# Spline-weight FFN, state-space scan and routed top-8 mixture-of-experts layer

A Trainium2 kernel in raw Bass, and a series of changes to it. Each change is traced through the code, then its result is given.

The kernel runs five blocks in turn: `block_a` prepares the inputs of the scan, `block_b0` and `block_b` build spline weights and run the dense layer beside the scan, `block_c` normalises, routes and scatters rows by expert, and `block_d` runs the experts. In `block_c` each of four batches passes from vector to scalar to tensor and back, and gpsimd scatters 32 groups of rows per batch into `rows_d`. In `block_d`, 160 tiles of 128 rows go through four `rows` buffers and four weight slots, with `meta` giving each tile its row base, current slot, load slot and expert column. Each engine has its own program, and counted semaphores with explicit `wait_ge` lines order them. The sync engine loads rows and weights ahead, and gpsimd adds each finished tile into `out` one DMA at a time.

## The inputs

The reference program's inputs, by name, type and shape:

~~~text
x: float32 [4, 512, 512]
ctx_1024: float32 [4, 512, 256]
L0_xattn_Wq: float32 [128, 256]
L0_xattn_bq: float32 [128]
L0_xattn_Wk: float32 [128, 256]
L0_xattn_bk: float32 [128]
L0_ffn_gate_cp: float32 [8134]
L0_ffn_up_cp: float32 [8134]
L0_ffn_down_cp: float32 [8134]
L1_xattn_in_proj_w: float32 [512, 256]
L1_xattn_conv_w: float32 [512, 1, 4]
L1_xattn_conv_b: float32 [512]
L1_xattn_x_proj_w: float32 [48, 512]
L1_xattn_dt_proj_w: float32 [512, 16]
L1_xattn_dt_proj_b: float32 [512]
L1_xattn_A_log: float32 [512, 16]
L1_xattn_D: float32 [512]
L1_ffn_gate_kernel: float32 [512, 32]
L1_ffn_gate_proj: float32 [32, 512, 192]
L1_ffn_up_proj: float32 [32, 512, 192]
L1_ffn_down_proj: float32 [32, 192, 512]
~~~

## The kernel

This version passes the check below. Parts that the changes do not touch are left out, as marked.

~~~python
from contextlib import ExitStack
import numpy as np
import concourse.bass as bass
from concourse import mybir
ds = bass.ds
F32 = mybir.dt.float32
F32R = mybir.dt.float32r
U8, I32, U32 = mybir.dt.uint8, mybir.dt.int32, mybir.dt.uint32
ALU = mybir.AluOpType
ACT = mybir.ActivationFunctionType
AX = mybir.AxisListType.X
P = 128
NB, L, D = 4, 512, 512
DC = 256
KC = D // P
LT = L // P
NT = NB * LT
DK = 128
DI, NS, R, TAPS = 512, 16, 16, 4
INTER = 2048
NE, M, TOPK = 32, 192, 8
EPS = 1e-5
NCTRL = max(16, int(INTER * D / 128.9))
GW = 2 * P
NG = INTER // GW
IPAD = INTER + L
ROW = D + NE + 1
REGION = NB * L + P
NTILE = -(-(NB * L * TOPK // P + NE - 1) // 4) * 4
NMETA = NTILE + 4
NW4, AHEAD = 4, 3
BASE, NEW, SRC, DST, CUR, COL = range(6)
def spline_constants():
# ... lines 34 to 63 left out
def build(nc, a):
    ctx = ExitStack()
    def dram(name, shape):
        return nc.dram_tensor(name, shape, F32).ap()
# ... lines 68 to 70 left out
    with ctx:
        X = ctx.enter_context(nc.sbuf_tensor("X", [P, NT, D], F32))
        ident = ctx.enter_context(nc.sbuf_tensor("ident", [P, P], F32))
        negA = ctx.enter_context(nc.sbuf_tensor("negA", [P, KC, NS], F32))
        bank = [ctx.enter_context(nc.psum_tensor(f"bank{i}", [P, 512], F32)) for i in range(8)]
        block_a(nc, a, X, ident, negA, bank, dt_d, dtu_d, du_d, bc_d)
        with ExitStack() as s:
            hT = s.enter_context(nc.sbuf_tensor("hT", [P, KC, NB * L], F32))
            Rt = [s.enter_context(nc.sbuf_tensor(f"R{n}", [P, IPAD], F32)) for n in ("gate", "up", "down")]
            powers = s.enter_context(nc.sbuf_tensor("powers", [P, KC, 2, P], F32))
            block_b0(nc, a, X, ident, bank, hT, Rt, powers)
            block_b(nc, a, X, negA, bank, hT, Rt, powers, dt_d, dtu_d, du_d, bc_d, y_d)
        meta = ctx.enter_context(nc.sbuf_tensor("meta", [1, 6, NMETA], I32))
        block_c(nc, a, X, ident, bank, meta, y_d, rows_d)
        block_d(nc, a, ident, bank, meta, rows_d)
def mem(nc, s, block_name):
    def sb(name, shape, dt=F32):
        return s.enter_context(nc.sbuf_tensor(f"{block_name}_{name}", shape, dt))
    def sem(name):
        return s.enter_context(nc.semaphore(f"{block_name}_{name}"))
    return sb, sem
def block_a(nc, a, X, ident, negA, bank, dt_d, dtu_d, du_d, bc_d):
    with ExitStack() as s:
# ... lines 94 to 110 left out
        dtv, dtu, du = (sb(n, [P, KC, L]) for n in ("dtv", "dtu", "du"))
        ld_x, ld_w, ld_ctx = sem("ld_x"), sem("ld_w"), sem("ld_ctx")
        qk_ps, qk_sb = sem("qk_ps"), sem("qk_sb")
        in_ps, conv_seed, conv_step, conv_done, u_done = (sem(n) for n in ("in_ps", "conv_seed", "conv_step", "conv_done", "u_done"))
        passed = sem("passed")
        ln_var, ln_root = sem("ln_var"), sem("ln_root")
        ln_step, xn_done, xT_ps, xT_sb = sem("ln_step"), sem("xn_done"), sem("xT_ps"), sem("xT_sb")
# ... lines 118 to 123 left out
        NW = 13
        @block.sync
        def _(sp):
            for dst, name in ((ident[:, :], "ident"), (wqT[:, :, :], "wqT"), (wkT[:, :, :], "wkT"), (bq[:, :], "bq"),
                              (bk[:, :], "bk"), (inwT[:, :, :], "inwT"), (convw[:, :, :], "convw"),
                              (convb[:, :], "convb"), (xpT[:, :, :], "xpT"), (dpT[:, :], "dpT"), (dpb[:, :], "dpb"),
                              (Dp[:, :], "Dp"), (alog[:, :, :], "alog")):
                sp.dma_start(dst, a[name]).then_inc(ld_w, 16)
            for b in range(NB):
                sp.dma_start(X[:, b * LT:(b + 1) * LT, :], a["x"][b].rearrange("(t p) n -> p t n", p=P)).then_inc(ld_x, 16)
            with sp.Fori(0, NB) as b:
                sp.wait_ge(in_ps, b * 4)
                sp.dma_start(ctxT[:, :, :], a["ctxT"][ds(b, 1)].rearrange("o p c l -> p (o c) l")).then_inc(ld_ctx, 16)
                for wait, dst, src in ((xd_sb, bc_d[ds(b, 1)].rearrange("o n l -> (o n) l"), xdbl[R:R + 2 * NS, :]),
                                       (dt_done, dt_d[ds(b, 1)].rearrange("o k p l -> p (o k) l"), dtv[:, :, :]),
                                       (du_done, du_d[ds(b, 1)].rearrange("o k p l -> p (o k) l"), du[:, :, :]),
                                       (dtu_done, dtu_d[ds(b, 1)].rearrange("o k p l -> p (o k) l"), dtu[:, :, :])):
                    sp.wait_ge(wait, b + 1)
                    sp.dma_start(dst, src).then_inc(stored, 16)
            sp.wait_ge(stored, NB * 64)
        @block.tensor
        def _(pe):
            pe.wait_ge(ld_w, 16 * NW)
            with pe.Fori(0, NB) as b:
                pe.wait_ge(ld_ctx, b * 16 + 16)
# ... lines 149 to 188 left out
        def _(act):
            act.wait_ge(ld_w, 16 * NW)
            act.activation(alog[:, :, :], alog[:, :, :], ACT.Exp).then_inc(negA_exp, 1)
            with act.Fori(0, NB) as b:
# ... lines 193 to 229 left out
        def _(v):
# ... lines 231 to 233 left out
            with v.Fori(0, NB) as b:
# ... lines 235 to 237 left out
                v.wait_ge(ln_step, b * 3 + 1)
                v.sem_inc(passed)
                for t in range(LT):
                    i = v.bn_aggr(mv[:, t, :], st[:, t, :])
# ... lines 242 to 293 left out
        def _(g):
            with g.Fori(0, NB) as b:
                g.wait_ge(sp_ln, b)
                g.wait_ge(sp_fix, b)
                g.wait_ge(sp_exp, b + 1)
                g.sem_inc(passed)
                g.tensor_scalar(one[:, :, :], ex[:, :, :], 1.0, None, ALU.add).then_inc(sp_one, 1)
                g.wait_ge(dt_done, b + 1)
                g.wait_ge(u_done, b * 4 + 4)
                g.wait_ge(stored, b * 64)
                g.tensor_tensor(dtu[:, :, :], dtv[:, :, :], u[:, :, :], ALU.mult).then_inc(dtu_done, 1)
# ... lines 305 to 317 left out
def ln_root(act, rstd, stats, root, n):
    act.wait_ge(stats, 4 * n + 3)
    act.activation(rstd[:, :], rstd[:, :], ACT.Sqrt).then_inc(root, 1)
def ln_tile(v, X, t, mv, rstd, out):
    mean, scale = (c.rearrange("p o -> p o") for c in (mv[:, ds(t, 1), 0], rstd[:, ds(t, 1)]))
    return v.tensor_scalar(out, X[:, ds(t, 1), :].rearrange("p o n -> p (o n)"), mean, scale, ALU.subtract, ALU.mult)
# ... lines 324 to 332 left out
        def _(sp):
            sp.dma_start(table[:, :], a["table"]).then_inc(ld, 16)
            sp.dma_start(powers[:, :, :, :], a["powers"]).then_inc(ld, 16)
            for n, name in enumerate(("gate", "up", "down")):
                for q in range(4):
                    sp.dma_start(Rt[n][q:P:4, :], a["taps_" + name]).then_inc(ld, 16)
        @block.gpsimd
        def _(g):
            g.wait_ge(ld, 16 * 14)
            for n in range(3):
                g.tensor_tensor(Rt[n][:, :], Rt[n][:, :], table[:, :], ALU.mult).then_inc(r_done, 1)
            g.wait_ge(r_done, 3)
        @block.vector
        def _(v):
            ln_statistics(v, X, st, mv, rstd, stats, root, 0)
            with v.Fori(0, NT // 2) as pair:
                for j in range(2):
                    v.wait_ge(tr, pair * 2)
                    ln_tile(v, X, pair * 2 + j, mv, rstd, xn[:, j, :]).then_inc(xn_done, 1)
        @block.tensor
        def _(pe):
            with pe.Fori(0, NT // 2) as pair:
                for j in range(2):
                    pe.wait_ge(xn_done, pair * 2 + j + 1)
                    pe.wait_ge(hT_done, pair * 2)
                    for k in range(KC):
                        mm = pe.transpose(bank[j][:, k * P:(k + 1) * P], xn[:, j, k * P:(k + 1) * P], ident[:, :])
                    mm.then_inc(tr, 1)
        @block.scalar
        def _(act):
            ln_root(act, rstd, stats, root, 0)
            with act.Fori(0, NT // 2) as pair:
                for j in range(2):
                    act.wait_ge(tr, pair * 2 + j + 1)
                    act.activation(hT[:, :, ds((pair * 2 + j) * P, P)], bank[j][:, :].rearrange("p (k l) -> p k l", k=KC), ACT.Copy).then_inc(hT_done, 1)
def block_b(nc, a, X, negA, bank, hT, Rt, powers, dt_d, dtu_d, du_d, bc_d, y_d):
    with ExitStack() as s:
        sb, sem = mem(nc, s, "B")
        G, U = [bank[0], bank[2]], [bank[1], bank[3]]
# ... lines 372 to 380 left out
        NR, NQ = 3, 2
# ... lines 382 to 385 left out
        g_ps, u_ps, sil_done, inter_done, y_ps, add_done = (sem(n) for n in ("g_ps", "u_ps", "sil_done", "inter_done", "y_ps", "add_done"))
        passed = sem("passed")
        w_ps, w_first, w_done = sem("w_ps"), sem("w_first"), sem("w_done")
        dA_done, dBu_done, s_done, prod_done, yac_done, stored = (sem(n) for n in ("dA_done", "dBu_done", "s_done", "prod_done", "yac_done", "stored"))
        block = s.enter_context(nc.Block())
        NU = 6
        IT = 8 * 8
        def w_unit(unit, buf):
            if unit < 4:
                w = (Wg, Wu)[unit // 2][buf]
                return w[:, 2 * (unit % 2):2 * (unit % 2) + 2, :].rearrange("p c i -> p (c i)")
            return Wd[buf][:, unit - 4, :]
        def unit_order():
            return {(4 * h + 1 + unit // 2, unit % 2): (1 - h, unit) for h in range(2) for unit in range(NU)}
        UNITS = unit_order()
        COUNT = {k: n for n, k in enumerate(sorted(UNITS))}
        @block.sync
        def _(sp):
            sp.dma_start(words[0][:, :], a["masks"][0]).then_inc(ld_msk[0], 16)
            with sp.Fori(0, NB) as b:
                sp.wait_ge(s_done, b * IT)
                sp.dma_start(dtv[:, :, :], dt_d[ds(b, 1)].rearrange("o k p l -> p (o k) l")).then_inc(ld_dt, 16)
                sp.dma_start(dtu[:, :, :], dtu_d[ds(b, 1)].rearrange("o k p l -> p (o k) l")).then_inc(ld_dt, 16)
                for j in range(8):
                    if j >= 2:
                        sp.wait_ge(prod_done, b * IT + 8 * (j - 1))
                    else:
                        sp.wait_ge(prod_done, b * IT)
                    for m, t in ((0, Bb), (NS, Cb)):
                        src = bc_d[ds(b, 1), m + 2 * j:m + 2 * j + 2, :].rearrange("o n l -> o (n l)").broadcast_to([P, 2 * L])
                        sp.dma_start(t[j % 2][:, :, :].rearrange("p n l -> p (n l)"), src).then_inc(ld_bc[j % 2], 16)
                    if j == 0:
                        sp.wait_ge(stored, b * 16)
                        sp.dma_start(yac[:, :, :], du_d[ds(b, 1)].rearrange("o k p l -> p (o k) l")).then_inc(ld_yac, 16)
                        sp.wait_ge(w_done, b * 2 * NU + NU)
                        sp.dma_start(words[1][:, :], a["masks"][ds(b * 2 + 1, 1)].rearrange("o p n -> (o p) n")).then_inc(ld_msk[1], 16)
                    if j == 4:
                        sp.dma_start(words[0][:, :], a["masks"][ds(b * 2 + 2, 1)].rearrange("o p n -> (o p) n")).then_inc(ld_msk[0], 16)
                sp.wait_ge(yac_done, b * IT + IT)
                sp.dma_start(y_d[ds(b, 1)].rearrange("o k p l -> p (o k) l"), yac[:, :, :]).then_inc(stored, 16)
            sp.wait_ge(stored, NB * 16)
        def pe_unit(pe, unit, buf, b, done):
            pe.wait_ge(w_done, done)
            col = b * L + buf * GW if buf else b * L
            for ab, ps in enumerate((WA, WB)):
                if unit < 4:
# ... lines 432 to 434 left out
                else:
                    mm = pe.matmul(ps[:, :], powers[:, 2 * buf + unit - 4, ab, :], Rt[2][:, ds(b, D, 4)], start=True, stop=True)
            mm.then_inc(w_ps, 1)
        def act_unit(act, unit, buf, n):
            act.wait_ge(w_ps, n + 1)
            act.activation(w_unit(unit, buf), WA[:, :], ACT.Copy).then_inc(w_first, 1)
        def dve_unit(v, unit, buf, n, masks):
            v.wait_ge(ld_msk[buf], masks)
            v.wait_ge(w_first, n + 1)
            v.sem_inc(passed)
            m = msk[buf][:, (unit % 2) * 2 * GW:(unit % 2 + 1) * 2 * GW] if unit < 4 else msk[buf][:, 4 * GW + (unit - 4) * D:4 * GW + (unit - 3) * D]
            v.copy_predicated(w_unit(unit, buf), m, WB[:, :]).then_inc(w_done, 1)
        @block.tensor
        def _(pe):
            for unit in range(NU):
                pe_unit(pe, unit, 0, 0, unit)
            with pe.Fori(0, NB) as b:
                def w_slot(j, pos):
                    if (j, pos) in UNITS:
                        buf, unit = UNITS[(j, pos)]
                        n = NU + COUNT[(j, pos)]
                        pe_unit(pe, unit, buf, b if buf else b + 1, b * 2 * NU + n)
                def gate_up(j, ch):
                    q = 2 * j + ch
                    w, tb = j // 4, j % 4
                    pe.wait_ge(inter_done, b * 16 + max(q - 1, 0))
                    for ps, W, done in ((G[ch], Wg[w], g_ps), (U[ch], Wu[w], u_ps)):
                        for k in range(KC):
                            mm = pe.matmul(ps[:, :], W[:, k, ch * P:(ch + 1) * P], hT[:, k, tb * L:(tb + 1) * L], start=k == 0, stop=k == KC - 1)
                        mm.then_inc(done, 1)
                def down(j):
                    w = j // 4
                    pe.wait_ge(inter_done, b * 16 + 2 * j + 2)
                    for t in range(LT):
                        n = 4 * j + t
                        pe.wait_ge(add_done, b * 32 + max(n - 1, 0))
                        for ch in range(2):
                            mm = pe.matmul(Yb[t % 2][:, :], inter[j % 2][:, ch, t * P:(t + 1) * P], Wd[w][:, ch, :], start=ch == 0, stop=ch == 1)
                        mm.then_inc(y_ps, 1)
                for j in range(8):
                    if j % 4 == 0:
                        pe.wait_ge(w_done, b * 2 * NU + NU * (1 + j // 4))
                    w_slot(j, 0)
                    gate_up(j, 0)
                    w_slot(j, 1)
                    if j:
                        down(j - 1)
                    gate_up(j, 1)
                down(7)
        @block.scalar
        def _(act):
            for unit in range(NU):
                act_unit(act, unit, 0, unit)
            with act.Fori(0, NB) as b:
                def silu(j, ch):
                    q = 2 * j + ch
                    act.wait_ge(g_ps, b * 16 + q + 1)
                    act.wait_ge(inter_done, b * 16 + max(q - 1, 0))
                    act.activation(sil[ch][:, :], G[ch][:, :], ACT.Silu).then_inc(sil_done, 1)
                def decay(j, i):
                    n = 8 * j + i
                    act.wait_ge(s_done, b * IT + max(n - NR + 1, 0))
                    act.activation(dA[:, n % NR, :], dtv[:, i % 4, :], ACT.Exp, scale=negA[:, i % 4, 2 * j + i // 4:2 * j + i // 4 + 1]).then_inc(dA_done, 1)
                act.wait_ge(ld_dt, b * 32 + 32)
                for j in range(8):
                    for pos in range(2):
                        if (j, pos) in UNITS:
                            buf, unit = UNITS[(j, pos)]
                            act_unit(act, unit, buf, b * 2 * NU + NU + COUNT[(j, pos)])
                        for i in range(4 * pos, 4 * pos + 4):
                            decay(j, i)
                        silu(j, pos)
        @block.vector
        def _(v):
            for unit in range(NU):
                dve_unit(v, unit, 0, unit, 16)
            with v.Fori(0, NB) as b:
# ... lines 512 to 536 left out
                for j in range(8):
                    for i in range(8):
# ... lines 539 to 547 left out
                        if i in (0, 4) and (j, i // 4) in UNITS:
                            buf, unit = UNITS[(j, i // 4)]
                            dve_unit(v, unit, buf, b * 2 * NU + NU + COUNT[(j, i // 4)], b * 16 + (16 if buf else 32))
                scan(IT - 1)
                mult(7, 1)
# ... lines 553 to 555 left out
        def _(g):
            with g.Fori(0, NB) as b:
                def weigh(n):
                    j, i = n // 8, n % 8
                    if i == 0:
                        g.wait_ge(ld_bc[j % 2], b * 128 + 32 * (j // 2 + 1))
                    g.wait_ge(s_done, b * IT + n + 1)
                    g.wait_ge(yac_done, b * IT + max(n - NQ + 1, 0))
                    g.tensor_tensor(prod[:, n % NQ, :], S[:, n % NR, :], Cb[j % 2][:, i // 4, :], ALU.mult).then_inc(prod_done, 1)
                def gather(n):
                    g.wait_ge(prod_done, b * IT + n + 1)
                    g.wait_ge(yac_done, b * IT + max(n - 3, 0))
                    g.tensor_tensor(yac[:, n % 4, :], yac[:, n % 4, :], prod[:, n % NQ, :], ALU.add).then_inc(yac_done, 1)
                for n in range(IT):
                    weigh(n)
                    if n == 1:
                        g.wait_ge(ld_yac, b * 16 + 16)
                    if n:
                        gather(n - 1)
                gather(IT - 1)
def block_c(nc, a, X, ident, bank, meta, y_d, rows_d):
    with ExitStack() as s:
# ... lines 578 to 596 left out
        i0, i1 = sb("i0", [1, NMETA], I32), sb("i1", [1, NMETA], I32)
        padrow = sb("padrow", [1, NE], I32)
        stats, root, ln_step, ln_var, ln_rooted = sem("stats"), sem("root"), sem("ln_step"), sem("ln_var"), sem("ln_rooted")
        ld_y, ld_c = [sem(f"ld_y{i}") for i in range(2)], sem("ld_c")
        z_in, z_done, g_done, yT_ps, x2_done, h_in, h_ps, h_sb, lg_ps = (sem(n) for n in ("z_in", "z_done", "g_done", "yT_ps", "x2_done", "h_in", "h_ps", "h_sb", "lg_ps"))
        passed = sem("passed")
        r_step, r_in, r_exp, chosen_done, rank_ps, where_done, scattered, fill_done = (
            sem(n) for n in ("r_step", "r_in", "r_exp", "chosen_done", "rank_ps", "where_done", "scattered", "fill_done"))
        fT_ps, need_done, ends_ps, past_done, meta_ps, m_step, padrow_done, stored = (
            sem(n) for n in ("fT_ps", "need_done", "ends_ps", "past_done", "meta_ps", "m_step", "padrow_done", "stored"))
        block = s.enter_context(nc.Block())
        RS = 15
        out = a["out"]
        consts = ((gk[:, :, :], "gk"), (tok[:, :], "tok"), (before[:, :], "before"), (ones[:, :], "ones"), (fill[:, :], "fill"),
                  (pad[:, 0:ROW - 1], "pad"), (pad[:, ROW - 1:ROW].bitcast(I32), "pad_tok"), (incl[:, :], "incl"),
                  (neg_base[:, :], "neg_base"), (tau[:, :], "tau"), (tau0[:, :], "tau0"))
        @block.sync
        def _(sp):
            for b in range(2):
                sp.dma_start(y[b][:, :, :], y_d[b].rearrange("k p l -> p k l")).then_inc(ld_y[b], 16)
            for dst, name in consts:
                sp.dma_start(dst, a[name]).then_inc(ld_c, 16)
            sp.wait_ge(ld_c, 16 * len(consts))
            sp.dma_start(rows_d[NE * REGION:NE * REGION + P, :], pad[:, :]).then_inc(stored, 16)
            sp.dma_start(out[NT * P:NT * P + P, :], pad[:, 0:D]).then_inc(stored, 16)
            for b in range(NB):
                if b + 2 < NB:
                    sp.wait_ge(g_done, b + 1)
                    sp.dma_start(y[b % 2][:, :, :], y_d[b + 2].rearrange("k p l -> p k l")).then_inc(ld_y[b % 2], 16)
                sp.wait_ge(x2_done, 4 * b + 4)
                sp.dma_start(out[b * L:(b + 1) * L, :].rearrange("(t p) n -> p t n", p=P), X[:, b * LT:(b + 1) * LT, :]).then_inc(stored, 16)
            sp.wait_ge(padrow_done, 1)
            for e in range(NE):
                first = sp.value_load(padrow[0:1, e:e + 1], min_val=e * REGION, max_val=(e + 1) * REGION - P)
                sp.dma_start(rows_d[ds(first, P), :], pad[:, :]).then_inc(stored, 16)
            sp.wait_ge(stored, 16 * (2 + NB + NE))
        @block.gpsimd
        def _(g):
            with g.Fori(0, NB // 2) as pair:
                for h in range(2):
                    g.wait_ge(where_done, pair * 2 + h + 1)
                    g.sem_inc(passed)
                    for t in range(LT):
                        for k in range(TOPK):
                            g.indirect_dma_start(rows_d[:, :], bass.IndirectOffsetOnAxis(ap=where[h][:, t, k:k + 1].bitcast(U32), axis=0),
                                                 row[h][:, t, :], None).then_inc(scattered, 16)
                    g.wait_ge(scattered, (pair * 2 + h + 1) * 16 * LT * TOPK)
        @block.vector
        def _(v):
            ln_statistics(v, X, st, mv, rstd, stats, root, 0)
            v.wait_ge(ld_c, 16 * len(consts))
            def one(t):
                return t[:, :].rearrange("p (t o) -> p t o", o=1).broadcast_to([P, LT, NE])
            def batch(base, h):
                def step(i, n):
                    i.then_inc(r_step, 1)
                    v.wait_ge(r_step, base * RS + n)
                    if n in (4, 5, 13):
                        v.sem_inc(passed)
                for t in range(LT):
                    i = ln_tile(v, X, base * LT + t, mv, rstd, z[:, t, :])
                i.then_inc(z_in, 1)
                v.wait_ge(z_done, base + 1)
                v.wait_ge(ld_y[h], pair * 16 + 16)
                v.tensor_tensor(yg[:, :, :], y[h][:, :, :], z[:, :, :], ALU.mult).then_inc(g_done, 1)
                for t in range(LT):
                    v.wait_ge(yT_ps, base * 4 + t + 1)
                    x = X[:, ds(base * LT + t, 1), :].rearrange("p o n -> p (o n)")
                    v.tensor_tensor(x, bank[t][:, :], x, ALU.add).then_inc(x2_done, 1)
                v.wait_ge(x2_done, base * 4 + 4)
                v.sem_inc(passed)
                for t in range(LT):
                    i = v.bn_stats(st2[:, t, :], X[:, ds(base * LT + t, 1), :])
                i.then_inc(ln_step, 1)
                v.wait_ge(ln_step, base * 3 + 1)
                v.sem_inc(passed)
                for t in range(LT):
                    i = v.bn_aggr(mv2[:, t, :], st2[:, t, :])
                i.then_inc(ln_step, 1)
                v.wait_ge(ln_step, base * 3 + 2)
                v.tensor_scalar(rstd2[:, :], mv2[:, :, 1], EPS, None, ALU.add).then_inc(ln_var, 1)
                v.wait_ge(ln_rooted, base + 1)
                v.reciprocal(rstd2[:, :], rstd2[:, :]).then_inc(ln_step, 1)
                v.wait_ge(ln_step, base * 3 + 3)
                v.wait_ge(scattered, pair * ((1 + h) * 16 * LT * TOPK))
                for t in range(LT):
                    v.tensor_scalar(row[h][:, t, 0:D], X[:, ds(base * LT + t, 1), :].rearrange("p o n -> p (o n)"), mv2[:, t, 0:1],
                                    rstd2[:, t:t + 1], ALU.subtract, ALU.mult).then_inc(h_in, 1)
                v.tensor_copy(row[h][:, :, ROW - 1:ROW].bitcast(I32), tok[:, ds(base * LT, LT)].rearrange("p (t o) -> p t o", o=1))
                v.wait_ge(lg_ps, base + 1)
                logits = bank[0][:, 0:LT * NE].rearrange("p (t e) -> p t e", t=LT)
                step(v.tensor_reduce(mx[:, :], logits, AX, ALU.max), 1)
                v.tensor_tensor(lg[:, :, :], logits, one(mx), ALU.subtract).then_inc(r_in, 1)
                v.wait_ge(r_exp, base + 1)
                step(v.tensor_reduce(sm[:, :], ex[:, :, :], AX, ALU.add), 2)
                step(v.reciprocal(inv[:, :], sm[:, :]), 3)
                step(v.tensor_tensor(pr[:, :, :], ex[:, :, :], one(inv), ALU.mult), 4)
                for t in range(LT):
                    i = v.max(top[:, t, :], pr[:, t, :])
                step(i, 5)
                for t in range(LT):
                    i = v.match_replace(rest[:, t, :], top[:, t, :], pr[:, t, :], -1.0)
                step(i, 6)
                step(v.tensor_scalar(chosen[:, :, :], rest[:, :, :], 0.0, None, ALU.is_lt), 7)
                v.sem_inc(chosen_done)
                step(v.tensor_tensor(rest[:, :, :], chosen[:, :, :], pr[:, :, :], ALU.mult), 8)
                step(v.tensor_reduce(tsum[:, :], rest[:, :, :], AX, ALU.add), 9)
                step(v.reciprocal(tinv[:, :], tsum[:, :]), 10)
                step(v.tensor_tensor(row[h][:, :, D:D + NE], rest[:, :, :], one(tinv), ALU.mult), 11)
                v.wait_ge(rank_ps, base + 1)
                ranks = bank[1][:, 0:LT * NE].rearrange("p (t e) -> p t e", t=LT)
                step(v.tensor_tensor(place[:, :, :], ranks, fill[:, :].rearrange("p (o e) -> p o e", o=1).broadcast_to([P, LT, NE]), ALU.add), 12)
# ... lines 709 to 713 left out
                step(v.tensor_tensor(fill[:, :], bank[2][:, 0:NE], fill[:, :], ALU.add), 15)
                v.sem_inc(fill_done)
            with v.Fori(0, NB // 2) as pair:
                for h in range(2):
# ... lines 718 to 721 left out
            def step(i):
                n[0] += 1
                i.then_inc(m_step, 1)
                v.wait_ge(m_step, n[0])
# ... lines 726 to 741 left out
            step(v.tensor_scalar(i0[:, :], ev[:, :], float(AHEAD), None, ALU.add))
            step(v.tensor_scalar(meta[:, DST, :], i0[:, :], NW4 - 1, None, ALU.bitwise_and))
            step(v.tensor_copy(i1[:, :], ev[:, :]))
            step(v.tensor_scalar(meta[:, CUR, :], i1[:, :], NW4 - 1, None, ALU.bitwise_and))
            step(v.tensor_scalar(meta[:, COL, :], ev[:, :], float(NE - 1), None, ALU.min))
        @block.scalar
        def _(act):
            ln_root(act, rstd, stats, root, 0)
            with act.Fori(0, NB) as b:
                act.wait_ge(z_in, b + 1)
                act.activation(z[:, :, :], z[:, :, :], ACT.Silu).then_inc(z_done, 1)
                act.wait_ge(ln_var, b + 1)
                act.activation(rstd2[:, :], rstd2[:, :], ACT.Sqrt).then_inc(ln_rooted, 1)
                for t in range(LT):
                    act.wait_ge(h_ps, b * 4 + t + 1)
                    act.activation(hT[:, t, :], bank[4 + t][:, :], ACT.Copy).then_inc(h_sb, 1)
                act.wait_ge(r_in, b + 1)
                act.activation(ex[:, :, :], lg[:, :, :], ACT.Exp).then_inc(r_exp, 1)
        @block.tensor
        def _(pe):
            pe.wait_ge(ld_c, 16 * len(consts))
            with pe.Fori(0, NB // 2) as pair:
                for h in range(2):
                    b = pair * 2 + h
                    pe.wait_ge(g_done, b + 1)
                    for t in range(LT):
                        for k in range(KC):
                            mm = pe.transpose(bank[t][:, k * P:(k + 1) * P], yg[:, k, t * P:(t + 1) * P], ident[:, :])
                        mm.then_inc(yT_ps, 1)
                    for t in range(LT):
                        pe.wait_ge(h_in, b * 4 + t + 1)
                        for k in range(KC):
                            mm = pe.transpose(bank[4 + t][:, k * P:(k + 1) * P], row[h][:, t, k * P:(k + 1) * P], ident[:, :])
                        mm.then_inc(h_ps, 1)
                    for t in range(LT):
                        pe.wait_ge(h_sb, b * 4 + t + 1)
                        for k in range(KC):
                            mm = pe.matmul(bank[0][:, t * NE:(t + 1) * NE], hT[:, t, k * P:(k + 1) * P], gk[:, k, :], start=k == 0, stop=k == KC - 1)
                    mm.then_inc(lg_ps, 1)
                    pe.wait_ge(chosen_done, b + 1)
                    for t in range(LT):
                        for q in range(t):
                            pe.matmul(bank[1][:, t * NE:(t + 1) * NE], ones[:, :], chosen[:, q, :], start=q == 0, stop=False)
                        pe.matmul(bank[1][:, t * NE:(t + 1) * NE], before[:, :], chosen[:, t, :], start=t == 0, stop=True)
                    for t in range(LT):
                        mm = pe.matmul(bank[2][:, 0:NE], ones[:, :], chosen[:, t, :], start=t == 0, stop=t == LT - 1)
                    mm.then_inc(rank_ps, 1)
                    pe.wait_ge(fill_done, b + 1)
            pe.transpose(bank[3][0:NE, 0:P], fill[:, :], ident[:, :]).then_inc(fT_ps, 1)
            pe.wait_ge(need_done, 1)
            pe.matmul(bank[4][0:NE, 0:1], incl[:, :], need[:, :], start=True, stop=True).then_inc(ends_ps, 1)
            pe.wait_ge(past_done, 1)
            pe.matmul(bank[5][0:1, 0:NMETA], ones[0:NE, 0:1], past[:, :], start=True, stop=True)
            pe.matmul(bank[6][0:1, 0:NMETA], need[:, :], past[:, :], start=True, stop=True).then_inc(meta_ps, 1)
def block_d(nc, a, ident, bank, meta, rows_d):
    with ExitStack() as s:
        sb, sem = mem(nc, s, "D")
        GUW, MH = 2 * M, M // 2
        wgu, wd = sb("wgu", [P, NW4, KC * GUW]), sb("wd", [MH, NW4, 2 * D])
        rows = [sb(f"rows{i}", [P, ROW]) for i in range(4)]
        xT = [sb(f"xT{i}", [P, KC * P]) for i in range(2)]
        sil, inner = [sb(f"sil{i}", [P, M]) for i in range(2)], [sb(f"inner{i}", [P, M]) for i in range(2)]
        iT = [sb(f"iT{i}", [MH, 2 * P]) for i in range(2)]
        ysb = [sb(f"y{i}", [P, D]) for i in range(4)]
        pT, piT, pgu, py = bank[0], bank[1], [bank[2], bank[3]], [bank[4], bank[5]]
        ld_rows, ld_w, ld_w0 = [sem(f"ld_rows{i}") for i in range(4)], [sem(f"ld_w{i}") for i in range(4)], sem("ld_first_w")
        passed = sem("passed")
        xT_ps, xT_sb, gu_ps, sil_done, inner_done, iT_ps, iT_sb, y_ps, y_sb, added = (
            sem(n) for n in ("xT_ps", "xT_sb", "gu_ps", "sil_done", "inner_done", "iT_ps", "iT_sb", "y_ps", "y_sb", "added"))
        block = s.enter_context(nc.Block())
        def field(eng, f, tile, hi):
            return eng.value_load(meta[0:1, f, ds(tile, 1)], min_val=0, max_val=hi)
        @block.sync
        def _(sp):
            def load_rows(tile, i):
                first = field(sp, BASE, tile, NE * REGION)
                sp.dma_start(rows[i][:, :], rows_d[ds(first, P), :]).then_inc(ld_rows[i], 16)
            for e in range(AHEAD):
                sp.dma_start(wgu[:, e, :], a["wgu"][e]).then_inc(ld_w0, 16)
                sp.dma_start(wd[:, e, :], a["wd"][e]).then_inc(ld_w0, 16)
            for i in range(4):
                load_rows(i, i)
            with sp.Fori(0, NTILE // 4) as q:
                for i in range(4):
                    new = field(sp, NEW, q * 4 + i, 1)
                    src, dst = field(sp, SRC, q * 4 + i, NE - 1), field(sp, DST, q * 4 + i, NW4 - 1)
                    for W, name in ((wgu, "wgu"), (wd, "wd")):
                        sp.dma_start(W[:, ds(dst, 1), :].rearrange("p o n -> p (o n)"), a[name][ds(src, 1)].rearrange("o p n -> p (o n)"),
                                     cond=new > 0).then_inc(ld_w[i], 16)
                    sp.wait_ge(added, 16 * (q * 4 + i) + 16)
                    load_rows(q * 4 + i + 4, i)
            for i in range(4):
                sp.wait_ge(ld_rows[i], 16 * (NTILE // 4 + 1))
                sp.wait_ge(ld_w[i], 32 * (NTILE // 4))
        @block.tensor
        def _(pe):
            def turn_rows(n, i):
                pe.wait_ge(ld_rows[i], (n - i) // 4 * 16 + 16 if isinstance(n, int) else n)
                for k in range(KC):
                    mm = pe.transpose(pT[:, k * P:(k + 1) * P], rows[i][:, k * P:(k + 1) * P], ident[:, :])
                mm.then_inc(xT_ps, 1)
            def gate_up(buf, i):
                for k in range(KC):
                    mm = pe.matmul(pgu[i % 2][:, 0:GUW], xT[i % 2][:, k * P:(k + 1) * P],
                                   wgu[:, ds(buf, 1), k * GUW:(k + 1) * GUW].rearrange("p o n -> p (o n)"), start=k == 0, stop=k == KC - 1)
                mm.then_inc(gu_ps, 1)
            turn_rows(0, 0)
            buf = field(pe, CUR, 0, NW4 - 1)
            pe.wait_ge(ld_w0, 32 * AHEAD)
            pe.wait_ge(xT_sb, 1)
            gate_up(buf, 0)
            turn_rows(1, 1)
            with pe.Fori(0, NTILE // 4) as q:
                for i in range(4):
                    t = q * 4 + i
                    buf, next_buf = field(pe, CUR, t, NW4 - 1), field(pe, CUR, t + 1, NW4 - 1)
                    pe.wait_ge(inner_done, t + 1)
                    for c in range(2):
                        mm = pe.transpose(piT[0:MH, c * P:(c + 1) * P], inner[i % 2][:, c * MH:(c + 1) * MH], ident[:, :])
                    mm.then_inc(iT_ps, 1)
                    pe.wait_ge(xT_sb, t + 2)
                    if i >= AHEAD - 1:
                        pe.wait_ge(ld_w[i + 1 - AHEAD], q * 32 + 32)
                    else:
                        pe.wait_ge(ld_w[i + 5 - AHEAD], q * 32)
                    gate_up(next_buf, i + 1)
                    j = (i + 2) % 4
                    pe.wait_ge(ld_rows[j], (q * 16 + 16) if i + 2 < 4 else (q * 16 + 32))
                    for k in range(KC):
                        mm = pe.transpose(pT[:, k * P:(k + 1) * P], rows[j][:, k * P:(k + 1) * P], ident[:, :])
                    mm.then_inc(xT_ps, 1)
                    pe.wait_ge(iT_sb, t + 1)
                    for c in range(2):
                        mm = pe.matmul(py[i % 2][:, :], iT[i % 2][:, c * P:(c + 1) * P],
                                       wd[:, ds(buf, 1), c * D:(c + 1) * D].rearrange("p o n -> p (o n)"), start=c == 0, stop=c == 1)
                    mm.then_inc(y_ps, 1)
        @block.scalar
        def _(act):
            def turn(n, i):
                act.wait_ge(xT_ps, n + 1)
                act.activation(xT[i % 2][:, :], pT[:, :], ACT.Copy).then_inc(xT_sb, 1)
            def silu(n, i):
                act.wait_ge(gu_ps, n + 1)
                act.activation(sil[i % 2][:, :], pgu[i % 2][:, 0:M], ACT.Silu).then_inc(sil_done, 1)
            turn(0, 0)
            silu(0, 0)
            turn(1, 1)
            with act.Fori(0, NTILE // 4) as q:
                for i in range(4):
                    silu(q * 4 + i + 1, i + 1)
                    turn(q * 4 + i + 2, i + 2)
        @block.vector
        def _(v):
            def weigh(tile, i):
                col = field(v, COL, tile, NE - 1)
                v.wait_ge(sil_done, tile + 1)
                v.scalar_tensor_tensor(out=inner[i % 2][:, :], in0=sil[i % 2][:, :], scalar=rows[i % 4][:, ds(col + D, 1)],
                                       in1=pgu[i % 2][:, M:2 * M], op0=ALU.mult, op1=ALU.mult).then_inc(inner_done, 1)
            weigh(0, 0)
            with v.Fori(0, NTILE // 4) as q:
                for i in range(4):
                    t = q * 4 + i
                    v.wait_ge(iT_ps, t + 1)
                    v.tensor_copy(iT[i % 2][:, :], piT[0:MH, 0:2 * P]).then_inc(iT_sb, 1)
                    weigh(t + 1, i + 1)
                    v.wait_ge(y_ps, t + 1)
                    v.tensor_copy(ysb[i][:, :], py[i % 2][:, :]).then_inc(y_sb, 1)
        @block.gpsimd
        def _(g):
            with g.Fori(0, NTILE // 4) as q:
                for i in range(4):
                    g.wait_ge(y_sb, q * 4 + i + 1)
                    g.sem_inc(passed)
                    g.indirect_dma_start(a["out"], bass.IndirectOffsetOnAxis(ap=rows[i][:, ROW - 1:ROW].bitcast(U32), axis=0),
                                         ysb[i][:, :], None, compute_op=ALU.add).then_inc(added, 16)
                    g.wait_ge(added, 16 * (q * 4 + i) + 16)
def kernel(**inputs):
    import concourse.bacc as bacc
    from concourse.bass_utils import run_bass_kernel_spmd as run
    x = {k: np.ascontiguousarray(v) for k, v in inputs.items()}
    table, taps, powers, masks = spline_constants()
    def chunked(w):
        return w.reshape(-1, P, w.shape[-1]).transpose(1, 0, 2)
    def windows(cp):
        return np.where(taps >= 0, cp[np.maximum(taps, 0)], np.float32(0)).reshape(KC * 2 * 4, IPAD)
    gu = np.concatenate([x["L1_ffn_gate_proj"], x["L1_ffn_up_proj"]], 2)
    gu = gu.reshape(NE, KC, P, 2 * M).transpose(0, 2, 1, 3).reshape(NE, P, KC * 2 * M)
    down = x["L1_ffn_down_proj"].reshape(NE, 2, M // 2, D).transpose(0, 2, 1, 3).reshape(NE, M // 2, 2 * D)
    tiles = np.arange(NMETA, dtype=np.float32)
    region = np.arange(NE, dtype=np.float32) * REGION + 1
    arrays = {
        "x": x["x"],
        "ctxT": x["ctx_1024"].transpose(0, 2, 1).reshape(NB, 2, P, L).transpose(0, 2, 1, 3),
        "wqT": chunked(x["L0_xattn_Wq"].T), "wkT": chunked(x["L0_xattn_Wk"].T),
        "bq": x["L0_xattn_bq"].reshape(P, 1), "bk": x["L0_xattn_bk"].reshape(P, 1),
        "inwT": chunked(x["L1_xattn_in_proj_w"].T),
        "convw": x["L1_xattn_conv_w"].reshape(KC, P, TAPS).transpose(1, 0, 2),
        "convb": x["L1_xattn_conv_b"].reshape(KC, P).T,
        "xpT": chunked(x["L1_xattn_x_proj_w"].T), "dpT": x["L1_xattn_dt_proj_w"].T,
        "dpb": x["L1_xattn_dt_proj_b"].reshape(KC, P).T, "Dp": x["L1_xattn_D"].reshape(KC, P).T,
        "alog": chunked(x["L1_xattn_A_log"]),
        "taps_gate": windows(x["L0_ffn_gate_cp"]), "taps_up": windows(x["L0_ffn_up_cp"]),
        "taps_down": windows(x["L0_ffn_down_cp"]),
        "gk": chunked(x["L1_ffn_gate_kernel"]),
        "wgu": gu, "wd": down,
        "tok": np.arange(NB * L, dtype=np.int32).reshape(NT, P).T,
        "before": np.triu(np.ones((P, P), np.float32), 1), "ones": np.ones((P, P), np.float32),
        "fill": np.tile(region, (P, 1)), "neg_base": -region[:, None], "incl": np.triu(np.ones((NE, NE), np.float32)),
        "pad": np.zeros((P, ROW - 1), np.float32), "pad_tok": NB * L + np.arange(P, dtype=np.int32)[:, None],
        "tau": np.tile(tiles, (NE, 1)), "tau0": tiles[None],
        "ident": np.eye(P, dtype=np.float32), "table": table, "powers": powers.reshape(P, KC, 2, P), "masks": masks.view(np.int32),
    }
    nc = bacc.Bacc("TRN2", target_bir_lowering=False, num_devices=1)
    a, sent = {}, {}
    for name, v in arrays.items():
        sent[f"in_{name}"] = np.ascontiguousarray(v)
        a[name] = nc.dram_tensor(f"in_{name}", v.shape, mybir.dt.from_np(v.dtype), kind="ExternalInput").ap()
    a["out"] = nc.dram_tensor("out_x", (NB * L + P, D), F32, kind="ExternalOutput").ap()
# ... lines 960 to 962 left out
~~~

## The check

Each version is built for the chip and then run in the instruction-level simulator with its race detector on. The run must end, and the outputs must be finite and agree with the reference within bounds. A version can fail by a data race (a PSUM bank conflict among them), a semaphore race, a deadlock, NaN or inf, wrong values, a read of memory that it has not written, or a refusal by the build. The simulator fills memory that was never written with NaN and refuses most reads of bytes that still belong to an earlier tile.

## Change 1, to the kernel above

~~~diff
--- before.py
+++ after.py
@@ -635,7 +635,6 @@
             with g.Fori(0, NB // 2) as pair:
                 for h in range(2):
                     g.wait_ge(where_done, pair * 2 + h + 1)
-                    g.sem_inc(passed)
                     for t in range(LT):
                         for k in range(TOPK):
                             g.indirect_dma_start(rows_d[:, :], bass.IndirectOffsetOnAxis(ap=where[h][:, t, k:k + 1].bitcast(U32), axis=0),
@@ -805,7 +804,6 @@
         ysb = [sb(f"y{i}", [P, D]) for i in range(4)]
         pT, piT, pgu, py = bank[0], bank[1], [bank[2], bank[3]], [bank[4], bank[5]]
         ld_rows, ld_w, ld_w0 = [sem(f"ld_rows{i}") for i in range(4)], [sem(f"ld_w{i}") for i in range(4)], sem("ld_first_w")
-        passed = sem("passed")
         xT_ps, xT_sb, gu_ps, sil_done, inner_done, iT_ps, iT_sb, y_ps, y_sb, added = (
             sem(n) for n in ("xT_ps", "xT_sb", "gu_ps", "sil_done", "inner_done", "iT_ps", "iT_sb", "y_ps", "y_sb", "added"))
         block = s.enter_context(nc.Block())
@@ -911,7 +909,6 @@
             with g.Fori(0, NTILE // 4) as q:
                 for i in range(4):
                     g.wait_ge(y_sb, q * 4 + i + 1)
-                    g.sem_inc(passed)
                     g.indirect_dma_start(a["out"], bass.IndirectOffsetOnAxis(ap=rows[i][:, ROW - 1:ROW].bitcast(U32), axis=0),
                                          ysb[i][:, :], None, compute_op=ALU.add).then_inc(added, 16)
                     g.wait_ge(added, 16 * (q * 4 + i) + 16)
~~~

The change deletes `g.sem_inc(passed)` ahead of the indirect DMAs in `block_c` and `block_d`, together with the semaphore `passed` of `block_d`. Two things are to be checked: whether every scatter in `block_c` reads `where[h]` and `row[h]` only after the writes that `where_done` covers, and whether the accumulating DMA in `block_d` reads `ysb[i]` only after the copy that `y_sb` counts.

In `block_c`, `g.wait_ge(where_done, pair * 2 + h + 1)` stands ahead of each group of LT * TOPK = 32 `indirect_dma_start` calls; over two pairs and two values of `h` it asks for 1, 2, 3 and 4. The Trainium skill's DMA page places a semaphore wait on the issuing sequencer before dispatch, so all 32 calls, which follow in program order, are held by that line. The deleted `g.sem_inc(passed)` came after the wait and named neither `where[h]` nor `row[h]`, and no printed wait of `block_c` names `passed`. The reads still follow the covered writes.

In `block_d`, `v.tensor_copy(ysb[i][:, :], py[i % 2][:, :]).then_inc(y_sb, 1)` adds one on completion for each tile. `g.wait_ge(y_sb, q * 4 + i + 1)` is therefore met once the copy of tile 4q + i is in `ysb[i]`, and the accumulating DMA is issued behind it. `g.wait_ge(added, 16 * (q * 4 + i) + 16)` still keeps one such DMA in flight. `block_d` is printed whole and uses `passed` only in its creation and this increment, so both leave together with no name undefined.

Verdict: it passes the check.

Result: the version passed the check.

## Change 2, on top of change 1

~~~diff
--- before.py
+++ after.py
@@ -650,8 +650,6 @@
                 def step(i, n):
                     i.then_inc(r_step, 1)
                     v.wait_ge(r_step, base * RS + n)
-                    if n in (4, 5, 13):
-                        v.sem_inc(passed)
                 for t in range(LT):
                     i = ln_tile(v, X, base * LT + t, mv, rstd, z[:, t, :])
                 i.then_inc(z_in, 1)
@@ -663,7 +661,6 @@
                     x = X[:, ds(base * LT + t, 1), :].rearrange("p o n -> p (o n)")
                     v.tensor_tensor(x, bank[t][:, :], x, ALU.add).then_inc(x2_done, 1)
                 v.wait_ge(x2_done, base * 4 + 4)
-                v.sem_inc(passed)
                 for t in range(LT):
                     i = v.bn_stats(st2[:, t, :], X[:, ds(base * LT + t, 1), :])
                 i.then_inc(ln_step, 1)
@@ -828,9 +825,6 @@
                                      cond=new > 0).then_inc(ld_w[i], 16)
                     sp.wait_ge(added, 16 * (q * 4 + i) + 16)
                     load_rows(q * 4 + i + 4, i)
-            for i in range(4):
-                sp.wait_ge(ld_rows[i], 16 * (NTILE // 4 + 1))
-                sp.wait_ge(ld_w[i], 32 * (NTILE // 4))
         @block.tensor
         def _(pe):
             def turn_rows(n, i):
@@ -838,21 +832,20 @@
                 for k in range(KC):
                     mm = pe.transpose(pT[:, k * P:(k + 1) * P], rows[i][:, k * P:(k + 1) * P], ident[:, :])
                 mm.then_inc(xT_ps, 1)
-            def gate_up(buf, i):
+            def gate_up(tile, i):
+                buf = field(pe, CUR, tile, NW4 - 1)
                 for k in range(KC):
                     mm = pe.matmul(pgu[i % 2][:, 0:GUW], xT[i % 2][:, k * P:(k + 1) * P],
                                    wgu[:, ds(buf, 1), k * GUW:(k + 1) * GUW].rearrange("p o n -> p (o n)"), start=k == 0, stop=k == KC - 1)
                 mm.then_inc(gu_ps, 1)
             turn_rows(0, 0)
-            buf = field(pe, CUR, 0, NW4 - 1)
             pe.wait_ge(ld_w0, 32 * AHEAD)
             pe.wait_ge(xT_sb, 1)
-            gate_up(buf, 0)
+            gate_up(0, 0)
             turn_rows(1, 1)
             with pe.Fori(0, NTILE // 4) as q:
                 for i in range(4):
                     t = q * 4 + i
-                    buf, next_buf = field(pe, CUR, t, NW4 - 1), field(pe, CUR, t + 1, NW4 - 1)
                     pe.wait_ge(inner_done, t + 1)
                     for c in range(2):
                         mm = pe.transpose(piT[0:MH, c * P:(c + 1) * P], inner[i % 2][:, c * MH:(c + 1) * MH], ident[:, :])
@@ -862,13 +855,14 @@
                         pe.wait_ge(ld_w[i + 1 - AHEAD], q * 32 + 32)
                     else:
                         pe.wait_ge(ld_w[i + 5 - AHEAD], q * 32)
-                    gate_up(next_buf, i + 1)
+                    gate_up(t + 1, i + 1)
                     j = (i + 2) % 4
                     pe.wait_ge(ld_rows[j], (q * 16 + 16) if i + 2 < 4 else (q * 16 + 32))
                     for k in range(KC):
                         mm = pe.transpose(pT[:, k * P:(k + 1) * P], rows[j][:, k * P:(k + 1) * P], ident[:, :])
                     mm.then_inc(xT_ps, 1)
                     pe.wait_ge(iT_sb, t + 1)
+                    buf = field(pe, CUR, t, NW4 - 1)
                     for c in range(2):
                         mm = pe.matmul(py[i % 2][:, :], iT[i % 2][:, c * P:(c + 1) * P],
                                        wd[:, ds(buf, 1), c * D:(c + 1) * D].rearrange("p o n -> p (o n)"), start=c == 0, stop=c == 1)
~~~

The change removes two `passed` increments in `block_c` and the closing `ld_rows` and `ld_w` waits in `block_d`, and loads `CUR` inside `gate_up` and before the `wd` matmuls. Two things are to be checked: whether every DMA counted by `ld_rows` and `ld_w` has completed before the kernel ends, and whether each matmul on `wgu` and `wd` uses the slot that `CUR` gives for its tile.

`NTILE` is 160, so the sync loop makes 40 trips. Each `rows[i]` gets one load before the loop and one per trip: 41 loads, a final `ld_rows[i]` of 41 * 16 = 656. What still waits on these counts is the tensor program. At q = 39 its line `(q * 16 + 16) if i + 2 < 4 else (q * 16 + 32)` asks 656 of `ld_rows[0]` and `ld_rows[1]`, but only 640 of `ld_rows[2]` and `ld_rows[3]`. The last loads into `rows[2]` and `rows[3]`, for tiles 162 and 163, go out after the sync program's `added` waits, and nothing waits for them. `ld_w[2]` and `ld_w[3]` are likewise asked for 1248 of 1280, though those transfers are conditional on `new > 0`; the rows loads are not.

The slots are right: `gate_up(0, 0)` and `gate_up(t + 1, i + 1)` index `CUR` by the tile multiplied, and `buf` is loaded with `t` ahead of the `wd` matmuls.

No engine reads tiles 162 and 163, so output values on a chip do not depend on them. The program nevertheless ends with no engine ordered after two semaphore increments, which is a semaphore race.

Verdict: it fails with a semaphore race.

Result: the version failed with a semaphore race.

~~~text
SemaphoreRace: The program ends on core 0 but no engine of the core is ordered after these semaphore increments. Wait for each on core 0 before the program ends (a plain Pool drain also waits for Pool's own DMAs):
  semaphore $208 D_ld_rows2: SP (I-5028) (incremented it to 656)
  semaphore $209 D_ld_rows3: SP (I-5136) (incremented it to 656)
~~~

## Change 3, to the kernel above

~~~diff
--- before.py
+++ after.py
@@ -830,9 +830,6 @@
                                      cond=new > 0).then_inc(ld_w[i], 16)
                     sp.wait_ge(added, 16 * (q * 4 + i) + 16)
                     load_rows(q * 4 + i + 4, i)
-            for i in range(4):
-                sp.wait_ge(ld_rows[i], 16 * (NTILE // 4 + 1))
-                sp.wait_ge(ld_w[i], 32 * (NTILE // 4))
         @block.tensor
         def _(pe):
             def turn_rows(n, i):
~~~

The change deletes the loop at the end of the sync program of `block_d` that waited for the final counts of `ld_rows` and `ld_w`. Two things are to be checked: whether every load into `rows` issued in the last pass over `q` has completed before the kernel ends, and whether every load into `wgu` and `wd` counted by `ld_w` has completed by then.

The loop over `q` makes NTILE // 4 = 160 // 4 = 40 trips. With the load before the loop, each `rows[i]` is filled 41 times and `ld_rows[i]` ends at 656. The tensor program holds the remaining waits: for i = 0 and 1 it asks `q * 16 + 16` of `ld_rows[2]` and `ld_rows[3]`, for i = 2 and 3 it asks `q * 16 + 32` of `ld_rows[0]` and `ld_rows[1]`. At q = 39 these are 640 and 656. The 41st loads into `rows[0]` and `rows[1]` are awaited; those into `rows[2]` and `rows[3]` are issued behind the last two `added` waits of the sync program and awaited by nobody.

For the weights, `ld_w[0]` and `ld_w[1]` are awaited at 39 * 32 + 32 = 1280, their full count. `ld_w[2]` and `ld_w[3]` are awaited only to 1248, but their last transfers carry `cond=new > 0`, while the rows loads carry no condition and decide by themselves.

Those two loads are for tiles 162 and 163, which no engine reads, so no output value on a chip depends on them. The end of the program is still unordered after their increments: a semaphore race.

Verdict: it fails with a semaphore race.

Result: the version failed with a semaphore race.

~~~text
SemaphoreRace: The program ends on core 0 but no engine of the core is ordered after these semaphore increments. Wait for each on core 0 before the program ends (a plain Pool drain also waits for Pool's own DMAs):
  semaphore $208 D_ld_rows2: SP (I-5038) (incremented it to 656)
  semaphore $209 D_ld_rows3: SP (I-5146) (incremented it to 656)
~~~

## Change 4, on top of change 1

~~~diff
--- before.py
+++ after.py
@@ -828,9 +828,6 @@
                                      cond=new > 0).then_inc(ld_w[i], 16)
                     sp.wait_ge(added, 16 * (q * 4 + i) + 16)
                     load_rows(q * 4 + i + 4, i)
-            for i in range(4):
-                sp.wait_ge(ld_rows[i], 16 * (NTILE // 4 + 1))
-                sp.wait_ge(ld_w[i], 32 * (NTILE // 4))
         @block.tensor
         def _(pe):
             def turn_rows(n, i):
~~~

The change removes from `block_d` the final sync-engine loop, which waited on each `ld_rows[i]` and `ld_w[i]` after the last tile. Two things are to be checked: whether the last transfers counted by each `ld_w[i]` are complete when the kernel ends, and whether the last `load_rows` transfer into each `rows[i]` is complete when the kernel ends.

Each trip over `q` adds two transfers of 16 to every `ld_w[i]`, and there are 160 // 4 = 40 trips, so each ends at 1280. The tensor program asks `q * 32 + 32` of `ld_w[0]` and `ld_w[1]`, which is 1280 at q = 39. It asks `q * 32` of `ld_w[2]` and `ld_w[3]`, 1248 at q = 39. The last transfers of that second pair are unawaited, but each goes out under `cond=new > 0`, so they rest on the `NEW` row of `meta`.

The rows loads have no condition. One `load_rows(i, i)` and 40 `load_rows(q * 4 + i + 4, i)` bring each `ld_rows[i]` to 41 * 16 = 656. The tensor program's largest waits are 39 * 16 + 32 = 656 on `ld_rows[0]` and `ld_rows[1]`, and 39 * 16 + 16 = 640 on `ld_rows[2]` and `ld_rows[3]`. The sync program issues the final fills of `rows[2]` and `rows[3]` as its closing work and stops.

They belong to tiles 162 and 163, which no engine consumes, so a chip's output values are untouched. Yet the program ends with no engine ordered after the last increments of `ld_rows[2]` and `ld_rows[3]`, a semaphore race.

Verdict: it fails with a semaphore race.

Result: the version failed with a semaphore race.

~~~text
SemaphoreRace: The program ends on core 0 but no engine of the core is ordered after these semaphore increments. Wait for each on core 0 before the program ends (a plain Pool drain also waits for Pool's own DMAs):
  semaphore $208 D_ld_rows2: SP (I-5036) (incremented it to 656)
  semaphore $209 D_ld_rows3: SP (I-5144) (incremented it to 656)
~~~
